# A change to a kernel

A Trainium2 kernel in raw Bass. Each change is traced through the code before it is run; then its result is given, and at the end why.

## The inputs

The reference program's inputs, by name, type and shape:

~~~text
x: float32 [2, 512, 128]
ctx_1024: float32 [2, 32, 128]
mask_BxS2_bk1: bool [2, 32]
mask_BxS2_bk0: bool [2, 32]
L0_xattn_Wq: float32 [128, 128]
L0_xattn_Wk: float32 [128, 128]
L0_xattn_Wv: float32 [128, 128]
L0_xattn_Wo: float32 [128, 128]
L0_ffn_gate_w: float32 [128, 8]
L0_ffn_sh_gate: float32 [128, 256]
L0_ffn_sh_up: float32 [128, 256]
L0_ffn_sh_down: float32 [256, 128]
L0_ffn_rt_gate: float32 [8, 128, 256]
L0_ffn_rt_up: float32 [8, 128, 256]
L0_ffn_rt_down: float32 [8, 256, 128]
L1_xattn_rms_scale: float32 [128]
L1_xattn_q_w: float32 [4, 128, 32]
L1_xattn_kv_w: float32 [2, 1, 128, 32]
L1_xattn_out_w: float32 [4, 32, 128]
L1_ffn_gate_w: float32 [128, 8]
L1_ffn_w1: float32 [8, 128, 512]
L1_ffn_b1: float32 [8, 512]
L1_ffn_w2: float32 [8, 512, 128]
L1_ffn_b2: float32 [8, 128]
~~~

## The kernel

This version passes the check below. Parts that the changes do not touch are left out, as marked.

~~~python
from contextlib import ExitStack
import numpy as np
import concourse.bass as bass
from concourse import mybir
ALU = mybir.AluOpType
ACT = mybir.ActivationFunctionType
F32 = mybir.dt.float32
F16 = mybir.dt.float16
BF16 = mybir.dt.bfloat16
U8 = mybir.dt.uint8
U32 = mybir.dt.uint32
I32 = mybir.dt.int32
AX_X = mybir.AxisListType.X
P = 128
STRIP = P // 2
B, S, D = 2, 512, 128
T = S // P
HALVES = (0, 1), (2, 3)
SC = 32
H0, H1 = 16, 4
HD0, HD1 = D // H0, D // H1
E = 8
I0 = 256
C0 = I0 // P
F1 = 512
C1 = F1 // P
U0 = E + 1
W0C = 2 * I0 + C0 * D
W1C = F1 + C1 * D
WB1, WB2, W1B = W1C, W1C + C1, W1C + C1 + D
LN_EPS, RMS_EPS = 1e-5, 1e-6
MASKED0, MASKED1 = 3.0e38, 2.3819763e38
LATE = 4
WARM = 30
EPS = {"a": LN_EPS, "A": LN_EPS, "b": RMS_EPS * LN_EPS / (1.0 + RMS_EPS), "B": LN_EPS}
RMS_SCALE = (1.0 + RMS_EPS) ** -0.5
STAGES = "aAbB"
MORE = (S - 1) // STRIP, (2 * S - E) // STRIP
STRIPS = tuple(E + m for m in MORE)
J = tuple((n + 1) // 2 for n in STRIPS)
# ... lines 41 to 46 stand in the diff
N0 = 12
VC = HD1 + H0 // T
PA_ = dict(ctxT=0, wkT=64, wvT=192, bm0s=320, bm0=336, wq=352, ident=480, woT=608, _end=736)
PA_KEYS = PA_["wq"]
PB_ = dict(qw=0, kw=128, vw=160, ow=192, rms=320, gate0=321, gate1=329, b1=337, bm1=369, bm1s=373,
           cosk=377, sink=409, iota=441, _end=449)
def two_moe_layers(nc, x, pack_a, pack_b, selectors, b2_rows, rope_q, ctx, masks, w0, w1, out):
    with ExitStack() as stack:
        def sb(name, shape, dt=F32):
            return stack.enter_context(nc.sbuf_tensor(name, shape, dt))
        def sem(name):
            return stack.enter_context(nc.semaphore(name))
        bank = [stack.enter_context(nc.psum_tensor(f"bank{i}", [P, 512], F32)) for i in range(8)]
        X = sb("X", [P, B, T, D])
        pa = sb("pa", [P, PA_["_end"]])
        pb = sb("pb", [P, PB_["_end"]])
        rope = sb("rope", [P, 2, S])
        ctx_sb = sb("ctx_sb", [B * SC, D])
        mask_u8 = sb("mask_u8", [1, 2, B * SC], U8)
        maskb = sb("maskb", [P, 2, B * SC], BF16)
        w1s = sb("w1s", [P, E, W1B])
        w_home = sb("w_home", [P, max((U0 + MORE[0]) * W0C, W0C + RING * W1B)])
        w0s = w_home[:, 0:U0 * W0C].rearrange("p (u c) -> p u c", u=U0)
        wmore0 = w_home[:, U0 * W0C:(U0 + MORE[0]) * W0C].rearrange("p (m c) -> p m c", m=MORE[0])
        wmore1 = w_home[:, W0C:W0C + RING * W1B].rearrange("p (m c) -> p m c", m=RING)
        upper = sb("upper", [P, P], BF16)
        ones = sb("ones", [P, P], BF16)
        lane = sb("lane", [P, P], F16)
# ... lines 75 to 80 left out
        more_no = sb("more_no", [1, MORE[1], E])
# ... lines 82 to 148 left out
        past = sb("past", [1, MORE[1], E])
        owner = sb("owner", [1, MORE[1]])
        owner_i = sb("owner_i", [1, B, MORE[1]], I32)
        rank1 = sb("rank1", [P, T, E])
        sel = sb("sel", [P, T, 4, STRIP])
        nothing = sel[:].rearrange("p t j r -> p (t j r)")
        goal = sb("goal", [P, J[1]], U32)
        late_goal = sb("late_goal", [P, LATE])
        late_token = sb("late_token", [P, LATE])
        late_w = sb("late_w", [P, 4, LATE])
        selT = scores_home[:, 0:LATE]
        xg = sb("xg0", [P, J[1], D]), sb("xg1", [P, J[1], D + 2])
        xT = sb("xT", [P, 3, 2 * P])
        sg = sb("sg", [P, 2, 4 * P])
        hT = sb("hT", [P, 3, C1 * P])
        rows_home = keys_home[:].rearrange("p k b c -> p (k b c)"), PT[:].rearrange("p t c q -> p (t c q)")
        ys = [home[:, 0:J[1] * D].rearrange("p (j d) -> p j d", d=D) for home in rows_home]
        z_rows = [[nc.dram_tensor(f"z_rows{l}{g}", (S, D + 2 if l and g else D), F32, kind="Internal").ap()
                   for g in range(B)] for l in range(2)]
        y_tokens = nc.dram_tensor("y_tokens", (2 * S, D), F32, kind="Internal").ap()
        y_rows = [[nc.dram_tensor(f"y_rows{l}{g}", (J[l] * P, D), F32, kind="Internal").ap() for g in range(B)]
                  for l in range(2)]
        ident = pa[:, PA_["ident"]:PA_["ident"] + P]
        def a_(name, n):
            return pa[:, PA_[name]:PA_[name] + n]
        def b_(name, n):
            return pb[:, PB_[name]:PB_[name] + n]
        def over_rows(ap, n):
            return ap.unsqueeze(1).to_broadcast([ap.shape[0], n, ap.shape[1]])
        def over_cols(ap, n):
            return ap.unsqueeze(2).to_broadcast([ap.shape[0], ap.shape[1], n])
        names = """keys_in pa_in pb_in rope_in ctx_in mask_in ws_in w0_in w1_in z_stored out_stored
            const_set table_set maskb_set zeros_stored kv0_psum kbd0_set v0_set m0_psum m0_set
# ... lines 182 to 188 stand in the diff
            e_psum en_set eT_psum eT_set o0_psum x_in x0_set xc_set xa_set xf_set
            zT_psum zT_set""".split()
        s = {n: sem(n) for n in names}
        s.update({(n, g): sem(f"{n}{g}") for n in batch_names for g in range(B)})
        xg_in = [sem(f"xg_in{j}") for j in range(J[1])]
        yg_in = [sem(f"yg_in{k}") for k in range(2 * T)]
        y_stored = {k: sem(f"y_stored{k[0]}{k[1]}") for k in ((0, 0), (0, 1), (1, 0), (1, 1))}
        def nth(layer, g):
            return layer * B + g + 1
        def width(stage, k):
            n = T if stage in ("s0", "s1") else J[stage[0]]
            return min(2, n - 2 * k)
        def strips(layer, first, n):
            return range(first, min(first + n, STRIPS[layer]))
        def columns0(stage, k):
            return 4 * P if stage in ("s0", "s1") else C0 * STRIP * len(strips(0, 4 * k, 4))
# ... lines 205 to 211 stand in the diff
                return s["down_done"], UNITS[0, 1] + J[0] // 2
            return y_out(PAIRS[1, before // MORE[1]] + (E + before % MORE[1]) // 4)
        def weights(stage, strip):
            layer, g = stage
            if strip < E:
                return w1s[:, strip] if layer else w0s[:, 1 + strip]
            return wmore1[:, ring(g, strip)] if layer else wmore0[:, strip - E]
        def lanes(side):
            return slice(side * STRIP, (side + 1) * STRIP)
        def y_out(q):
            if q < 2:
                return s["yv_set"], q + 1
            if q < 10:
                return s["ya_set"], q - 1
            return s["yv_set"], q - 7
        def x_turned(n):
            return (s["xTa_set"], n + 1) if n < 8 else (s["xTv_set"], n - 7)
        def x_used(n):
            if n < 8:
                return s["up0_psum"], n + 3
            g = int(n >= TURNS[1, 1])
            last = UNITS[1, g] + min(2 * (n - TURNS[1, g]) + 1, J[1] - 1)
            return s["up1_psum"], 2 * (last - N0 + 1)
        def tile_bank(g, t):
            return bank[t + 4 * g]
        GATE, UP, TURNED = bank[0], bank[1], bank[2]
        def up_bank(g, j, half):
# ... lines 239 to 249 left out
        def gathered(layer, g, j):
            return layer + 1 if j < 2 else nth(layer, g) if j < J[0] else g + 1
# ... lines 252 to 257 left out
        def _(sp):
# ... lines 259 to 262 left out
            sp.dma_start(w0s[:, 0], w0[0]).then_inc(s["ws_in"], 16)
            for u in range(1, U0):
                sp.dma_start(w0s[:, u], w0[u]).then_inc(s["w0_in"], 16)
            sp.dma_start(ctx_sb[:], ctx).then_inc(s["ctx_in"], 16)
            def weights_in(e):
                sp.dma_start(w1s[:, e, 0:W1C], w1[e]).then_inc(s["w1_in"], 16)
            def biases_in():
                sp.dma_start(w1s[:, :, WB2:W1B], b2_rows[0:E].unsqueeze(0).to_broadcast([P, E, D])).then_inc(s["w1_in"], 16)
# ... lines 271 to 275 left out
            def rows_out(layer, g):
                if layer and g:
                    sp.wait_ge(s["zf_set", g], 2 * T)
                    sp.wait_ge(s["sc_set"], nth(1, g))
# ... lines 280 to 341 left out
        def _(pool):
# ... lines 343 to 355 left out
            nc.gpsimd.iota(more_no[:], [[1, MORE[1]], [0, E]], base=0, channel_multiplier=0,
# ... lines 357 to 364 left out
            def more_tables():
                nc.gpsimd.tensor_copy(w1s[:, :, WB1:WB2], b_("b1", E * C1).rearrange("p (e c) -> p e c", e=E))
# ... lines 367 to 372 left out
            def power(stage, g, tiles):
                n, first, end = STAGES.index(stage), tiles[0], tiles[-1] + 1
# ... lines 375 to 380 left out
            def rows_ready(layer, g):
                pool.wait_ge(s["z_stored"], 16 * nth(layer, g))
                pool.wait_ge(s["idx_set"], nth(layer, g))
            def gather_rows(layer, g, first, end):
                before = {(0, 1): (0, 0), (1, 0): (0, 1), (1, 1): (1, 0)}.get((layer, g))
                for j in range(first, end):
                    if before and j < J[before[0]]:
                        pool.wait_ge(s["xT_psum"], TURNS[before] + j // 2 + 1)
                    nc.gpsimd.indirect_dma_start(xg[g][:, j, 0:z_rows[layer][g].shape[1]], None, z_rows[layer][g],
                                                 bass.IndirectOffsetOnAxis(ap=idx[:, g, j:j + 1], axis=0)
                                                 ).then_inc(xg_in[j], 16)
            def gather_outputs(layer, g, first, end):
                for k in range(first, end):
# ... lines 394 to 401 left out
                    nc.gpsimd.indirect_dma_start(yg[:, k], None, y_rows[layer][g],
                                                 bass.IndirectOffsetOnAxis(ap=pos[:, g, k:k + 1], axis=0)
                                                 ).then_inc(yg_in[k], 16)
            def scatter_outputs(j):
# ... lines 406 to 409 left out
                nc.gpsimd.indirect_dma_start(y_tokens, bass.IndirectOffsetOnAxis(ap=goal[:, j:j + 1], axis=0), ys[1][:, j],
# ... lines 411 to 495 left out
        def _(act):
# ... lines 497 to 500 left out
            def copy(out_, in_):
                return nc.scalar.activation(out_, in_, ACT.Copy)
            def folded_keys(b):
                act.wait_ge(s["m0_psum"], b + 1)
                copy(M0[:, b], bank[4 + b][:]).then_inc(s["m0_set"], 1)
            def turned_rows0(g, h):
                act.wait_ge(s["zaT_psum", g], h + 1)
                copy(zaT[:, g, 2 * h * P:2 * (h + 1) * P],
# ... lines 509 to 512 left out
            def turned_probs0(g, t):
# ... lines 514 to 516 left out
                copy(PT[:, t].rearrange("p c q -> p (c q)"), tile_bank(g, t)[:]).then_inc(s["pT_set", g], 1)
            def turned_outputs0(g, t):
# ... lines 519 to 521 left out
                copy(eT[:, t], tile_bank(g, t)[:, 2 * P:3 * P]).then_inc(s["eT_set", g], 1)
            def turned_rows(layer, g, h):
                act.wait_ge(s["zT_psum", g], 2 * layer + h + 1)
                if layer:
                    act.wait_ge(s["up0_psum"], UNITS[f"s{g}"] + T // 2)
                copy(zT[:, g, 2 * h * P:2 * (h + 1) * P],
                     half_bank(layer, g, h)[:, 2 * P:4 * P]).then_inc(s["zT_set", g], 1)
            def squash(layer, g):
# ... lines 530 to 532 left out
                else:
                    act.wait_ge(s["top_set"], nth(0, g) * T)
# ... lines 535 to 537 left out
            def context1():
                act.wait_ge(s["context_psum"], 1)
                copy(mnT[:], bank[4][:, 0:B * SC]).then_inc(s["context_copied"], 1)
            def context1_values():
                act.wait_ge(s["context_psum"], 3)
                copy(VW1[:].rearrange("p b d -> p (b d)"), bank[4][:, 0:B * D]).then_inc(s["context_copied"], 1)
            def turned_rows1(g, h):
                act.wait_ge(s["zaT_psum", g], 2 + h + 1)
                copy(zaT[:, g, 2 * h * P:2 * (h + 1) * P],
                     half_bank(1, g, h)[:, 0:2 * P]).then_inc(s["zaT_set", g], 1)
            def exponents1(g, after):
                nc.scalar.preload_act_table(ACT.Exp)
                for h in range(2):
                    act.wait_ge(s["s1_sub"], 2 * g + h + 1)
                    rows = S1[:, 2 * h * H1:2 * (h + 1) * H1]
                    nc.scalar.activation(rows, rows, ACT.Exp).then_inc(s["s1_exp"], 1)
                nc.scalar.preload_act_table(after)
            def turned_probs1(g, h):
                n = 2 * g + h
                act.wait_ge(s["p1T_psum"], n + 1)
                if g:
                    act.wait_ge(s["o1_psum"], h + 1)
                copy(P1T[:, 2 * h:2 * h + 2].rearrange("p t q -> p (t q)"),
                     half_bank(1, g, h)[:, 2 * P:4 * P]).then_inc(s["p1T_set"], 1)
            def silu(stage, k):
                i, c = UNITS[stage] + k, columns0(stage, k)
                act.wait_ge(s["gate_psum"], i + 1)
                if i >= 2:
                    act.wait_ge(s["h0_set"], i - 1)
                nc.scalar.activation(sg[:, i % 2, 0:c], GATE[:, 0:c], ACT.Silu).then_inc(s["silu_set"], 1)
            def gelu(g, j, half):
                i = UNITS[1, g] + j
                if half == 0:
# ... lines 571 to 577 stand in the diff
                        bias = weights((1, g), strip)[:, WB1 + c:WB1 + c + 1]
                        o, side = c % 2 * P, strip % 2 * STRIP
# ... lines 580 to 585 stand in the diff
                if n >= 3:
                    act.wait_ge(*x_used(n - 3))
                copy(xT[:, n % 3, 0:c], TURNED[:, 0:c]).then_inc(s["xTa_set"], 1)
            def blocks_done(g, k):
                q, n = PAIRS[0, g] + k, width((0, g), k)
                act.wait_ge(s["down_done"], UNITS[0, g] + k + 1)
                copy(ys[g][:, 2 * k:2 * k + n].rearrange("p j d -> p (j d)"),
                     y_bank(q)[:, 0:n * P]).then_inc(s["ya_set"], 1)
            folded_keys(0)
            turned_rows0(0, 0)
            turned_rows0(0, 1)
            folded_keys(1)
            turned_rows0(1, 0)
            exponent0(0, 0)
            exponent0(0, 1)
            exponent0(0, 2)
            exponent0(0, 3)
            turned_probs0(0, 0)
            turned_probs0(0, 1)
            turned_probs0(0, 2)
            turned_probs0(0, 3)
            turned_outputs0(0, 0)
            turned_outputs0(0, 1)
            turned_outputs0(0, 2)
            turned_outputs0(0, 3)
            turned_rows0(1, 1)
            exponent0(1, 0)
            exponent0(1, 1)
            exponent0(1, 2)
            turned_rows(0, 0, 0)
            turned_rows(0, 0, 1)
            exponent0(1, 3)
            squash(0, 0)
            turned_probs0(1, 0)
            turned_probs0(1, 1)
            turned_probs0(1, 2)
            nc.scalar.preload_act_table(ACT.Silu)
            turned_probs0(1, 3)
            silu("s0", 0)
            turned_outputs0(1, 0)
            turned_outputs0(1, 1)
            turned_outputs0(1, 2)
            turned_outputs0(1, 3)
# ... lines 629 to 643 stand in the diff
            blocks_done(0, 2)
# ... lines 645 to 650 stand in the diff
            silu((0, 1), 2)
            rows_in(1, 3)
            silu((0, 1), 3)
            context1_values()
            blocks_done(1, 0)
            blocks_done(1, 1)
            turned_rows1(0, 0)
            turned_rows1(0, 1)
            exponents1(0, ACT.Silu)
            turned_probs1(0, 0)
            blocks_done(1, 2)
            blocks_done(1, 3)
            turned_probs1(0, 1)
            silu("s1", 0)
            turned_rows(1, 0, 0)
            turned_rows(1, 0, 1)
            squash(1, 0)
            silu("s1", 1)
# ... lines 669 to 674 stand in the diff
            gelu(0, 1, 1)
            exponents1(1, ACT.Gelu)
# ... lines 677 to 696 stand in the diff
            gelu(0, 9, 1)
            gelu(0, 10, 0)
            gelu(0, 10, 1)
            gelu(0, 11, 0)
# ... lines 701 to 718 stand in the diff
            gelu(1, 8, 1)
            gelu(1, 9, 0)
            gelu(1, 9, 1)
            gelu(1, 10, 0)
            gelu(1, 10, 1)
            gelu(1, 11, 0)
            gelu(1, 11, 1)
        @block.vector
        def _(dve):
            v = nc.vector
            def tables():
                dve.wait_ge(s["table_set"], 1)
                v.tensor_scalar(upper[:], lane[:], lane_of[:], None, ALU.is_gt)
            def statistics(stage, g, tiles):
                n = STAGES.index(stage)
                for t in tiles:
                    v.bn_stats(st[:, g, t], X[:, g, t]).then_inc(s["ln_stats", g], 1)
                for t in tiles:
                    dve.wait_ge(s["ln_stats", g], n * T + t + 1)
                    v.bn_aggr(mv[:, g, n, t], st[:, g, t]).then_inc(s["ln_aggr", g], 1)
                first, end = tiles[0], tiles[-1] + 1
                dve.wait_ge(s["ln_aggr", g], n * T + end)
                v.tensor_scalar(ve[:, g, n, first:end], mv[:, g, n, first:end, 1], EPS[stage], None,
                                ALU.add).then_inc(s["ln_var", g], len(tiles))
            def normalise(stage, g, tiles, out_):
                n = STAGES.index(stage)
                dve.wait_ge(s["ln_rstd", g], n * T + tiles[-1] + 1)
                for t in tiles:
                    v.tensor_scalar(out_[:, t], X[:, g, t], mv[:, g, n, t, 0:1], rstd[:, g, n, t:t + 1], ALU.subtract,
                                    ALU.mult).then_inc(s["za_set" if stage in "ab" else "zf_set", g], 1)
# ... lines 749 to 838 left out
            def route_top(layer, g, h):
                if (layer, g) == (0, 0):
                    dve.wait_ge(s["pb_in"], 16)
                n = (nth(layer, g) - 1) * T + 2 * h
                dve.wait_ge(s["lg_psum"], 2 * (nth(layer, g) - 1) + h + 1)
# ... lines 844 to 849 left out
            def route_choice(layer, g):
                n = nth(layer, g)
# ... lines 852 to 866 left out
            def scaled_rows(g):
                dve.wait_ge(s["th_set"], nth(0, g))
# ... lines 869 to 871 left out
            def select_first(layer):
                dve.wait_ge(s["table_set"], 4)
                dve.wait_ge(s["rank_psum"], nth(layer, 0))
# ... lines 875 to 883 left out
            def route_place(layer, g):
                n, kt = nth(layer, g), TOPK[layer] * T
# ... lines 886 to 927 left out
            def route_rows(layer, g):
                n = nth(layer, g)
# ... lines 930 to 936 left out
            def late_weights():
                dve.wait_ge(s["idx_set"], 4)
                v.tensor_copy(late_goal[:], goal[:, J[1] - LATE:J[1]])
                v.tensor_copy(late_token[:], idx[:, 1, J[1] - LATE:J[1]]).then_inc(s["late_step"], 1)
                for j in range(J[1] - LATE, J[1]):
                    dve.wait_ge(xg_in[j], 16 * gathered(1, 1, j))
                w = [xg[1][:, J[1] - LATE:J[1], D + k] for k in range(2)]
                dve.wait_ge(s["late_step"], 1)
                v.scalar_tensor_tensor(late_w[:, 0], late_goal[:], float(S), w[0], ALU.is_lt, ALU.mult)
                v.scalar_tensor_tensor(late_w[:, 1], late_goal[:], float(S), w[1], ALU.is_ge, ALU.mult
                                       ).then_inc(s["late_step"], 1)
                dve.wait_ge(s["late_step"], 2)
                v.scalar_tensor_tensor(late_w[:, 2], late_goal[:], float(2 * S), late_w[:, 1], ALU.is_lt, ALU.mult
                                       ).then_inc(s["late_step"], 1)
                dve.wait_ge(s["late_step"], 3)
                v.tensor_tensor(late_w[:, 3], late_w[:, 0], late_w[:, 2], ALU.add).then_inc(s["late_step"], 1)
            def select_late(j):
                m = j - (J[1] - LATE)
                dve.wait_ge(s["late_step"], 4)
                v.tensor_scalar(selT[:, m], token_row[:].rearrange("p t q -> p (t q)"), late_token[:, m:m + 1],
                                late_w[:, 3, m:m + 1], ALU.is_equal, ALU.mult).then_inc(s["selT_set"], 1)
            def route_more(layer, g):
                n, m = nth(layer, g), MORE[layer]
                ends = run[0:1, OVER:E * OVER + 1:OVER]
                v.tensor_tensor(past[:, 0:m], over_rows(ends, m), more_no[:, 0:m], ALU.is_le).then_inc(s["owner_step"], 1)
                dve.wait_ge(s["owner_step"], 3 * n - 2)
                v.reduce_sum(owner[:, 0:m], past[:, 0:m], AX_X).then_inc(s["owner_step"], 1)
# ... lines 964 to 985 stand in the diff
                if g:
                    v.tensor_scalar(ZW[:, :, D], th[:], 0.5, 0.5, ALU.mult, ALU.add)
                    v.tensor_scalar(ZW[:, :, D + 1], th[:], -0.5, 0.5, ALU.mult, ALU.add)
                v.tensor_scalar(sc[:, g, 1], th[:], -0.5, 0.5, ALU.mult, ALU.add).then_inc(s["sc_set"], 1)
            def hidden(stage, k):
                i, c = UNITS[stage] + k, columns0(stage, k)
                dve.wait_ge(s["silu_set"], i + 1)
                dve.wait_ge(s["up0_psum"], i + 1)
                if i >= 3:
                    dve.wait_ge(s["down_done"], i - 2)
                v.tensor_tensor(hT[:, i % 3, 0:c], sg[:, i % 2, 0:c], UP[:, 0:c], ALU.mult).then_inc(s["h0_set"], 1)
            def shared_done(g, k):
                q = PAIRS[f"s{g}"] + k
                dve.wait_ge(s["down_done"], UNITS[f"s{g}"] + k + 1)
                rows = X[:, g, 2 * k:2 * k + 2].rearrange("p t d -> p (t d)")
                v.tensor_tensor(rows, rows, y_bank(q)[:, 0:2 * P], ALU.add
                                ).then_inc(s["yv_set"], 1)
            def rows_in(g, k):
                n, c = TURNS[1, g] + k, P * width((1, g), k)
                dve.wait_ge(s["xT_psum"], n + 1)
                dve.wait_ge(*x_used(n - 3))
                v.tensor_copy(xT[:, n % 3, 0:c], TURNED[:, 0:c]).then_inc(s["xTv_set"], 1)
            def blocks_done(g, k):
                q = PAIRS[1, g] + k
                dve.wait_ge(s["down_done"], UNITS[1, g] + 2 * k + 2)
                dve.wait_ge(y_stored[0, g], 16 * J[0] // 2)
                for side in range(2):
                    rows, here = lanes(side), strips(1, 4 * k, 4)[side::2]
                    slots_ = [strip if strip < E else ring(g, strip) for strip in here]
                    home = w1s if here[0] < E else wmore1
                    step = 2 if slots_ == [slots_[0], slots_[0] + 2] else 1
                    for first in range(0, len(here), step):
# ... lines 1018 to 1032 left out
            def rotate(g, h):
                n = 2 * g + h
                dve.wait_ge(s["q_psum"], n + 1)
                dve.wait_ge(s["rope_in"], 16)
                if g:
                    dve.wait_ge(s["l1_psum"], h + 1)
# ... lines 1039 to 1042 left out
                last.then_inc(s["q_set"], 1)
            def less_maximum1(g, h):
                n = 2 * g + h
                dve.wait_ge(s["l1_psum"], n + 1)
                scores = half_bank(1, g, h)[:, 0:2 * P].rearrange("p (n s) -> p n s", s=SC)
                rows = slice(2 * h * H1, 2 * (h + 1) * H1)
                v.reduce_max(mx1[:, rows], scores, AX_X).then_inc(s["mx1_set"], 1)
                dve.wait_ge(s["mx1_set"], n + 1)
                if g:
                    dve.wait_ge(s["p1T_psum"], h + 1)
                v.tensor_tensor(S1[:, rows], scores, over_cols(mx1[:, rows], SC), ALU.subtract).then_inc(s["s1_sub"], 1)
            def normalise1(g, h):
                n = 2 * g + h
                rows = slice(2 * h * H1, 2 * (h + 1) * H1)
                dve.wait_ge(s["s1_exp"], n + 1)
                v.reduce_sum(sm1[:, rows], S1[:, rows], AX_X).then_inc(s["sums1_step"], 1)
                dve.wait_ge(s["sums1_step"], 2 * n + 1)
                v.reciprocal(rs1[:, rows], sm1[:, rows]).then_inc(s["sums1_step"], 1)
                dve.wait_ge(s["sums1_step"], 2 * n + 2)
                v.tensor_tensor(S1[:, rows], S1[:, rows], over_cols(rs1[:, rows], SC), ALU.mult).then_inc(s["p1_norm"], 1)
# ... lines 1063 to 1115 left out
            attended0(0, 3)
            statistics_A(0, 1)
            less_maximum0(1, 2)
            normalise_A(0, 0)
            normalise_A(0, 1)
            less_maximum0(1, 3)
            route_top(0, 0, 0)
            route_top(0, 0, 1)
            route_choice(0, 0)
            scaled_rows(0)
            route_place(0, 0)
            normalise0(1, 0)
            normalise0(1, 1)
            normalise0(1, 2)
            route_rows(0, 0)
            select_first(0)
            hidden("s0", 0)
            normalise0(1, 3)
            context_norm()
            attended0(1, 0)
            attended0(1, 1)
            attended0(1, 2)
            statistics_A(1, 0)
            attended0(1, 3)
            hidden("s0", 1)
            statistics_A(1, 1)
            shared_done(0, 0)
            normalise_A(1, 0)
# ... lines 1144 to 1153 stand in the diff
            scaled_rows(1)
            route_place(0, 1)
# ... lines 1156 to 1177 stand in the diff
            combine0(0, 0)
            combine0(0, 1)
            normalise_b(0, 0)
            normalise_b(0, 1)
            hidden((0, 1), 3)
            rotate(0, 0)
            rotate(0, 1)
            less_maximum1(0, 0)
            less_maximum1(0, 1)
            normalise1(0, 0)
            normalise1(0, 1)
            attended1(0, 0)
            attended1(0, 1)
            normalise_B(0, 0)
            normalise_B(0, 1)
            hidden("s1", 0)
            route_top(1, 0, 0)
            route_top(1, 0, 1)
            route_choice(1, 0)
            select_first(1)
            hidden("s1", 1)
            route_place(1, 0)
            shared_done(1, 0)
            shared_done(1, 1)
            route_rows(1, 0)
            rows_in(0, 0)
            combine0(1, 0)
            combine0(1, 1)
            normalise_b(1, 0)
            normalise_b(1, 1)
            route_more(1, 0)
            route_weights(0)
            rotate(1, 0)
            rotate(1, 1)
            rows_in(0, 1)
            less_maximum1(1, 0)
            less_maximum1(1, 1)
# ... lines 1215 to 1279 stand in the diff
            combine1(1, 2)
            combine1(2, 3)
            combine1(3, 4)
            select_late(8)
            select_late(9)
            select_late(10)
            select_late(11)
            blocks_done(1, 4)
            combine1(4, 5)
            blocks_done(1, 5)
            combine1(5, 6)
            combine1(6, 7)
            combine1(7, 8)
            combine_tokens(0)
            combine_tokens(1)
            results(0)
            results(1)
        @block.tensor
        def _(pe):
            mm, tr = nc.tensor.matmul, nc.tensor.transpose
            def warm():
                pe.wait_ge(s["const_set"], 1)
                for _ in range(WARM):
                    mm(bank[6][:, 0:P], ones[:], ones[:], start=True, stop=True)
            def keys():
                pe.wait_ge(s["const_set"], 1)
                pe.wait_ge(s["keys_in"], 16)
# ... lines 1307 to 1378 left out
            def rank(layer, g):
                n = nth(layer, g)
# ... lines 1381 to 1390 left out
            def inverse(layer, g):
                n, kt = nth(layer, g), TOPK[layer] * T
# ... lines 1393 to 1425 left out
            def queries(g, h):
# ... lines 1427 to 1430 left out
                last.then_inc(s["q_psum"], 1)
            def scores1(g, h):
                pe.wait_ge(s["q_set"], 2 * g + h + 1)
# ... lines 1434 to 1439 left out
                last.then_inc(s["l1_psum"], 1)
            def probs1(g, h):
                pe.wait_ge(s["p1_norm"], 2 * g + h + 1)
# ... lines 1443 to 1467 left out
                    pe.wait_ge(s["zs_set"], 1)
                pe.wait_ge(s["sel_set"], layer + 1)
                rows = ZF if layer else ZS
                for t in range(T):
                    for side in range(2):
                        last = mm(TURNED[lanes(side), 0:2 * P], rows[:, 0, t, lanes(side)],
                                  sel[:, t].rearrange("p j r -> p (j r)"), start=t == 0, stop=t == T - 1)
                last.then_inc(s["xT_psum"], 1)
            def combine_late(j):
                pe.wait_ge(*y_out(PAIRS[1, 1] + j // 2))
                pe.wait_ge(s["selT_set"], j - (J[1] - LATE) + 1)
                for t in range(T):
                    last = mm(bank[4][:, t * D:(t + 1) * D], selT[:, j - (J[1] - LATE), t * P:(t + 1) * P], ys[1][:, j],
                              start=j == J[1] - LATE and t == 0, stop=j == J[1] - 1 and t == T - 1)
                if j == J[1] - 1:
                    last.then_inc(s["late_psum"], 1)
            def rows_of(stage, strip):
                return xT[:, (TURNS[stage] + strip // 4) % 3, strip % 4 * STRIP:(strip % 4 + 1) * STRIP]
            def products0(home, stage, k, first):
                if stage in ("s0", "s1"):
                    for m in range(2):
                        rows = zT[:, int(stage[1]), (2 * k + m) * P:(2 * k + m + 1) * P]
                        for c in range(C0):
                            for side in range(2):
                                at = first + c * P + side * STRIP
                                last = mm(home[lanes(side), (2 * m + c) * P:(2 * m + c + 1) * P], w0s[:, 0, at:at + STRIP],
                                          rows, start=True, stop=True)
# ... lines 1495 to 1501 stand in the diff
                            last = mm(home[lanes(side), (2 * m + c) * STRIP:(2 * m + c + 1) * STRIP],
                                      weights(stage, strip)[:, at:at + STRIP], rows_of(stage, strip), start=True, stop=True)
                return last
            def gates0(stage, k):
                i = UNITS[stage] + k
                if stage in ("s0", "s1"):
                    if k == 0:
                        pe.wait_ge(s["ws_in"], 16)
                        pe.wait_ge(s["zT_set", int(stage[1])], 2)
                else:
                    pe.wait_ge(*x_turned(TURNS[stage] + k))
                    if k == 0:
                        pe.wait_ge(s["w0_in"], 16 * E)
                if i:
                    pe.wait_ge(s["silu_set"], i)
                else:
                    pe.wait_ge(s["oh_set"], 1)
                products0(GATE, stage, k, 0).then_inc(s["gate_psum"], 1)
            def ups0(stage, k):
                i = UNITS[stage] + k
                if i:
                    pe.wait_ge(s["h0_set"], i)
                products0(UP, stage, k, I0).then_inc(s["up0_psum"], 1)
            def downs0(stage, k):
                i, q = UNITS[stage] + k, PAIRS[stage] + k
                if q >= 2:
                    pe.wait_ge(*y_out(q - 2))
                else:
                    pe.wait_ge(s["x0_set", q], T)
                pe.wait_ge(s["h0_set"], i + 1)
                for m in range(2):
                    for c in range(C0):
                        if stage in ("s0", "s1"):
                            sides = [(side, (2 * m + c) * P + side * STRIP, w0s[:, 0]) for side in range(2)]
                        else:
                            sides = [(strip % 2, (2 * (strip - 4 * k) + c) * STRIP, weights(stage, strip))
                                     for strip in strips(0, 4 * k + 2 * m, 2)]
                        for side, o, w in sides:
                            last = mm(y_bank(q)[lanes(side), m * P:(m + 1) * P], hT[:, i % 3, o:o + STRIP],
                                      w[:, 2 * I0 + c * D:2 * I0 + (c + 1) * D], start=c == 0, stop=c == C0 - 1)
                last.then_inc(s["down_done"], 1)
            def up1(g, j, half):
                i = UNITS[1, g] + j
                here = strips(1, 2 * j, 2)
                if half == 0:
                    pe.wait_ge(*x_turned(TURNS[1, g] + j // 2))
# ... lines 1548 to 1554 stand in the diff
                    pe.wait_ge(s["h1_set"], C1 * (i - N0 - (2 if g and j else 1)) + 2 * half + 2)
                for c in (2 * half, 2 * half + 1):
                    for strip in here:
                        o = c % 2 * P + strip % 2 * STRIP
                        for side in range(2):
                            at = c * P + side * STRIP
                            last = mm(up_bank(g, j, half)[lanes(side), o:o + STRIP], weights((1, g), strip)[:, at:at + STRIP],
                                      rows_of((1, g), strip), start=True, stop=True)
                last.then_inc(s["up1_psum"], 1)
            def down1(g, j):
                i, q = UNITS[1, g] + j, PAIRS[1, g] + j // 2
                if j % 2 == 0:
                    pe.wait_ge(*y_out(q - 2))
                for c in range(C1):
                    pe.wait_ge(s["h1_set"], C1 * (i - N0) + c + 1)
                    for strip in strips(1, 2 * j, 2):
                        o = c * P + strip % 2 * STRIP
                        last = mm(y_bank(q)[lanes(strip % 2), j % 2 * P:(j % 2 + 1) * P], hT[:, i % 3, o:o + STRIP],
                                  weights((1, g), strip)[:, F1 + c * D:F1 + (c + 1) * D], start=c == 0, stop=c == C1 - 1)
                last.then_inc(s["down_done"], 1)
            warm()
            keys()
            values()
            fold_keys(0)
            turn_rows0(0, 0)
            fold_keys(1)
            turn_rows0(0, 1)
            scores0(0, 0)
# ... lines 1583 to 1855 left out
~~~

## The check

Each version is built for the chip and then run in the instruction-level simulator with its race detector on. The run must end, and the outputs must be finite and agree with the reference within bounds. A version can fail by a data race, a semaphore race, a deadlock, NaN or inf, wrong values, a read of memory that it has not written, or a refusal by the build. The simulator fills memory that was never written with NaN and refuses most reads of bytes that still belong to an earlier tile.

## Change 1, to the kernel above

~~~diff
--- before.py
+++ after.py
@@ -41,6 +41,7 @@
 TOPK = 1, 2
 OVER = S // STRIP - 1
 RING = 12
+BY_ACT = 2, 5, 8, 11, 14
 UNITS = {"s0": 0, (0, 0): 2, (0, 1): 6, "s1": 10, (1, 0): 12, (1, 1): 24}
 PAIRS = {"s0": 0, (0, 0): 2, (0, 1): 6, "s1": 10, (1, 0): 12, (1, 1): 18}
 TURNS = {(0, 0): 0, (0, 1): 4, (1, 0): 8, (1, 1): 14}
@@ -182,7 +183,7 @@
             context_step mn_set context_psum context_copied rms1_set wts1_set kr_step kvbd1_set
             mx0_set rs0_set lg_psum top_set ix_set oh_parts oh_set th_set sc_set zs_set df_set
             rank_psum place_step block_set row_set inv_psum idx_set
-            owner_step wmore_set q_psum q_set l1_psum mx1_set s1_sub s1_exp sums1_step p1_norm
+            owner_step w0more_set w1a_set w1v_set q_psum q_set l1_psum mx1_set s1_sub s1_exp sums1_step p1_norm
             p1T_psum p1T_set o1_psum rank1_set sel_set goal_set late_step selT_set y_scattered late_psum result_set
             xT_psum xTa_set xTv_set gate_psum up0_psum up1_psum silu_set h0_set h1_set down_done ya_set yv_set""".split()
         batch_names = """tokens_in ln_stats ln_aggr ln_var ln_rstd za_set zf_set zaT_psum zaT_set s_psum s_sub s_exp pT_psum pT_set
@@ -205,7 +206,11 @@
         def ring(g, strip):
             return (g * MORE[1] + strip - E) % RING
         def more_set(layer, g, strip):
-            return (layer * B * MORE[0] + g * MORE[layer]) + strip - E + 1
+            k = strip - E
+            if layer == 0:
+                return s["w0more_set"], g * MORE[0] + k + 1
+            same = [n for n in range(MORE[1]) if (n in BY_ACT) == (k in BY_ACT)]
+            return s["w1a_set" if k in BY_ACT else "w1v_set"], g * len(same) + same.index(k) + 1
         def ring_free(g, k):
             before = g * MORE[1] + k - RING
             if before < 0:
@@ -571,7 +576,8 @@
                     act.wait_ge(s["down_done"], i - 2)
                 here = strips(1, 2 * j, 2)
                 if here[-1] >= E and half == 0:
-                    act.wait_ge(s["wmore_set"], more_set(1, g, here[-1]))
+                    for strip in here:
+                        act.wait_ge(*more_set(1, g, strip))
                 act.wait_ge(s["up1_psum"], 2 * (i - N0) + half + 1)
                 for c in (2 * half, 2 * half + 1):
                     for strip in here:
@@ -580,6 +586,22 @@
                         last = nc.scalar.activation(hT[:, i % 3, c * P + side:c * P + side + STRIP],
                                                     up_bank(g, j, half)[:, o + side:o + side + STRIP], ACT.Gelu, bias=bias)
                     last.then_inc(s["h1_set"], 1)
+            def weights_more(layer, g, k):
+                act.wait_ge(s["owner_step"], 3 * nth(layer, g))
+                if layer == 0:
+                    act.wait_ge(s["w0_in"], 16 * E)
+                    if g:
+                        act.wait_ge(s["down_done"], UNITS[0, 0] + (E + k) // 4 + 1)
+                else:
+                    act.wait_ge(s["w1_in"], 16 * (E + 1))
+                    act.wait_ge(*ring_free(g, k))
+                e = act.value_load(owner_i[0:1, g, k:k + 1], min_val=0, max_val=E - 1)
+                if layer == 0:
+                    copy(wmore0[:, k], w0s[:, 1:U0][:, bass.ds(e, 1)].rearrange("p a c -> p (a c)")
+                         ).then_inc(s["w0more_set"], 1)
+                else:
+                    copy(wmore1[:, ring(g, E + k)], w1s[:, bass.ds(e, 1)].rearrange("p a c -> p (a c)")
+                         ).then_inc(s["w1a_set"], 1)
             def rows_in(g, k):
                 n, c = TURNS[0, g] + k, P * width((0, g), k)
                 act.wait_ge(s["xT_psum"], n + 1)
@@ -629,15 +651,26 @@
             rows_in(0, 0)
             silu("s0", 1)
             silu((0, 0), 0)
+            weights_more(0, 0, 0)
+            weights_more(0, 0, 1)
+            weights_more(0, 0, 2)
+            weights_more(0, 0, 3)
             turned_rows(0, 1, 0)
             turned_rows(0, 1, 1)
             rows_in(0, 1)
             squash(0, 1)
             rows_in(0, 2)
             silu((0, 0), 1)
+            weights_more(0, 0, 4)
+            weights_more(0, 0, 5)
+            weights_more(0, 0, 6)
             silu((0, 0), 2)
             rows_in(0, 3)
             silu((0, 0), 3)
+            weights_more(0, 1, 0)
+            weights_more(0, 1, 1)
+            weights_more(0, 1, 2)
+            weights_more(0, 1, 3)
             blocks_done(0, 0)
             blocks_done(0, 1)
             context1()
@@ -645,6 +678,9 @@
             rows_in(1, 0)
             blocks_done(0, 3)
             silu((0, 1), 0)
+            weights_more(0, 1, 4)
+            weights_more(0, 1, 5)
+            weights_more(0, 1, 6)
             rows_in(1, 1)
             rows_in(1, 2)
             silu((0, 1), 1)
@@ -669,6 +705,7 @@
             nc.scalar.preload_act_table(ACT.Gelu)
             gelu(0, 0, 0)
             gelu(0, 0, 1)
+            weights_more(1, 0, 2)
             turned_rows1(1, 0)
             turned_rows1(1, 1)
             gelu(0, 1, 0)
@@ -677,20 +714,24 @@
             turned_probs1(1, 0)
             gelu(0, 2, 0)
             gelu(0, 2, 1)
+            weights_more(1, 0, 5)
             turned_probs1(1, 1)
             gelu(0, 3, 0)
             gelu(0, 3, 1)
             gelu(0, 4, 0)
             gelu(0, 4, 1)
+            weights_more(1, 0, 8)
             turned_rows(1, 1, 0)
             turned_rows(1, 1, 1)
             squash(1, 1)
             gelu(0, 5, 0)
             gelu(0, 5, 1)
+            weights_more(1, 0, 11)
             gelu(0, 6, 0)
             gelu(0, 6, 1)
             gelu(0, 7, 0)
             gelu(0, 7, 1)
+            weights_more(1, 0, 14)
             gelu(0, 8, 0)
             gelu(0, 8, 1)
             gelu(0, 9, 0)
@@ -701,18 +742,23 @@
             gelu(0, 11, 1)
             gelu(1, 0, 0)
             gelu(1, 0, 1)
+            weights_more(1, 1, 2)
             gelu(1, 1, 0)
             gelu(1, 1, 1)
+            weights_more(1, 1, 5)
             gelu(1, 2, 0)
             gelu(1, 2, 1)
             gelu(1, 3, 0)
             gelu(1, 3, 1)
+            weights_more(1, 1, 8)
             gelu(1, 4, 0)
             gelu(1, 4, 1)
             gelu(1, 5, 0)
             gelu(1, 5, 1)
+            weights_more(1, 1, 11)
             gelu(1, 6, 0)
             gelu(1, 6, 1)
+            weights_more(1, 1, 14)
             gelu(1, 7, 0)
             gelu(1, 7, 1)
             gelu(1, 8, 0)
@@ -964,22 +1010,13 @@
                 dve.wait_ge(s["owner_step"], 3 * n - 1)
                 v.tensor_scalar(owner_i[:, g, 0:m], owner[:, 0:m], float(E - 1), None,
                                 ALU.min).then_inc(s["owner_step"], 1)
-            def weights_more(layer, g, k):
-                dve.wait_ge(s["owner_step"], 3 * nth(layer, g))
-                if layer == 0:
-                    dve.wait_ge(s["w0_in"], 16 * E)
-                    if g:
-                        dve.wait_ge(s["down_done"], UNITS[0, 0] + (E + k) // 4 + 1)
-                else:
-                    dve.wait_ge(s["w1_in"], 16 * (E + 1))
-                    dve.wait_ge(*ring_free(g, k))
+            def weights_more(g, k):
+                dve.wait_ge(s["owner_step"], 3 * nth(1, g))
+                dve.wait_ge(s["w1_in"], 16 * (E + 1))
+                dve.wait_ge(*ring_free(g, k))
                 e = dve.value_load(owner_i[0:1, g, k:k + 1], min_val=0, max_val=E - 1)
-                if layer == 0:
-                    v.tensor_copy(wmore0[:, k], w0s[:, 1:U0][:, bass.ds(e, 1)].rearrange("p a c -> p (a c)")
-                                  ).then_inc(s["wmore_set"], 1)
-                else:
-                    v.tensor_copy(wmore1[:, ring(g, E + k)], w1s[:, bass.ds(e, 1)].rearrange("p a c -> p (a c)")
-                                  ).then_inc(s["wmore_set"], 1)
+                v.tensor_copy(wmore1[:, ring(g, E + k)], w1s[:, bass.ds(e, 1)].rearrange("p a c -> p (a c)")
+                              ).then_inc(s["w1v_set"], 1)
             def route_weights(g):
                 dve.wait_ge(s["th_set"], nth(1, g))
                 v.tensor_scalar(sc[:, g, 0], th[:], 0.5, 0.5, ALU.mult, ALU.add)
@@ -1144,10 +1181,6 @@
             normalise_A(1, 1)
             hidden((0, 0), 0)
             route_more(0, 0)
-            weights_more(0, 0, 0)
-            weights_more(0, 0, 1)
-            weights_more(0, 0, 2)
-            weights_more(0, 0, 3)
             route_top(0, 1, 0)
             route_top(0, 1, 1)
             route_choice(0, 1)
@@ -1156,22 +1189,12 @@
             hidden((0, 0), 1)
             shared_done(0, 1)
             route_rows(0, 1)
-            weights_more(0, 0, 4)
-            weights_more(0, 0, 5)
-            weights_more(0, 0, 6)
             hidden((0, 0), 2)
             context_rows()
             hidden((0, 0), 3)
             route_more(0, 1)
             context_weights()
-            weights_more(0, 1, 0)
-            weights_more(0, 1, 1)
             hidden((0, 1), 0)
-            weights_more(0, 1, 2)
-            weights_more(0, 1, 3)
-            weights_more(0, 1, 4)
-            weights_more(0, 1, 5)
-            weights_more(0, 1, 6)
             hidden((0, 1), 1)
             context_keys()
             hidden((0, 1), 2)
@@ -1215,65 +1238,55 @@
             normalise1(1, 0)
             normalise1(1, 1)
             rows_in(0, 2)
-            weights_more(1, 0, 0)
-            weights_more(1, 0, 1)
+            weights_more(0, 0)
+            weights_more(0, 1)
             attended1(1, 0)
             attended1(1, 1)
-            weights_more(1, 0, 2)
             normalise_B(1, 0)
             normalise_B(1, 1)
-            weights_more(1, 0, 3)
+            weights_more(0, 3)
             blocks_done(0, 0)
             rows_in(0, 3)
             blocks_done(0, 1)
             rows_in(0, 4)
-            weights_more(1, 0, 4)
-            weights_more(1, 0, 5)
-            weights_more(1, 0, 6)
-            weights_more(1, 0, 7)
+            weights_more(0, 4)
+            weights_more(0, 6)
+            weights_more(0, 7)
             route_top(1, 1, 0)
             route_top(1, 1, 1)
             route_choice(1, 1)
             route_weights(1)
             route_place(1, 1)
             blocks_done(0, 2)
-            weights_more(1, 0, 8)
-            weights_more(1, 0, 9)
-            weights_more(1, 0, 10)
-            weights_more(1, 0, 11)
+            weights_more(0, 9)
+            weights_more(0, 10)
             route_rows(1, 1)
             rows_in(0, 5)
             blocks_done(0, 3)
-            weights_more(1, 0, 12)
-            weights_more(1, 0, 13)
-            weights_more(1, 0, 14)
+            weights_more(0, 12)
+            weights_more(0, 13)
             route_more(1, 1)
             rows_in(1, 0)
             blocks_done(0, 4)
             rows_in(1, 1)
-            weights_more(1, 1, 0)
-            weights_more(1, 1, 1)
+            weights_more(1, 0)
+            weights_more(1, 1)
             blocks_done(0, 5)
             rows_in(1, 2)
-            weights_more(1, 1, 2)
-            weights_more(1, 1, 3)
+            weights_more(1, 3)
             blocks_done(1, 0)
-            weights_more(1, 1, 4)
-            weights_more(1, 1, 5)
-            weights_more(1, 1, 6)
-            weights_more(1, 1, 7)
+            weights_more(1, 4)
+            weights_more(1, 6)
+            weights_more(1, 7)
             rows_in(1, 3)
             blocks_done(1, 1)
             combine1(0, 1)
-            weights_more(1, 1, 8)
-            weights_more(1, 1, 9)
-            weights_more(1, 1, 10)
-            weights_more(1, 1, 11)
+            weights_more(1, 9)
+            weights_more(1, 10)
             rows_in(1, 4)
             blocks_done(1, 2)
-            weights_more(1, 1, 12)
-            weights_more(1, 1, 13)
-            weights_more(1, 1, 14)
+            weights_more(1, 12)
+            weights_more(1, 13)
             late_weights()
             rows_in(1, 5)
             blocks_done(1, 3)
@@ -1495,7 +1508,7 @@
                     return last
                 for m, strip in enumerate(strips(0, 4 * k, 4)):
                     if strip >= E and first == 0:
-                        pe.wait_ge(s["wmore_set"], more_set(0, stage[1], strip))
+                        pe.wait_ge(*more_set(0, stage[1], strip))
                     for c in range(C0):
                         for side in range(2):
                             at = first + c * P + side * STRIP
@@ -1548,7 +1561,8 @@
                 if j == 0 and half == 0:
                     pe.wait_ge(s["w1_in"], 16 * (E + 1))
                 if here[-1] >= E and half == 0:
-                    pe.wait_ge(s["wmore_set"], more_set(1, g, here[-1]))
+                    for strip in here:
+                        pe.wait_ge(*more_set(1, g, strip))
                 if i == N0:
                     pe.wait_ge(s["h0_set"], N0)
                 else:
~~~

### Trace

**Step 1. The diff, hunk by hunk.**
- Constants: `BY_ACT = 2, 5, 8, 11, 14` is new.
- Names: `wmore_set` becomes `w0more_set`, `w1a_set`, `w1v_set`.
- `more_set` now returns a semaphore and a value, with a sub-count per engine for layer 1.
- `gelu`: its wait on one strip becomes a wait on each strip of `here`.
- ACT gets `weights_more(layer, g, k)`, writing `wmore0` or `wmore1` by an activation copy, with reads at a register offset.
- ACT sequence, layer 0: (0,0) copies 0-3 follow `silu((0, 0), 0)`, and 4-6 follow `silu((0, 0), 1)`. (0,1) copies 0-3 follow `silu((0, 0), 3)`, and 4-6 follow `silu((0, 1), 0)`.
- ACT sequence, layer 1: copies 2, 5, 8, 11, 14 of both batches go between gelus.
- DVE `weights_more(g, k)` keeps layer 1 only and increments `w1v_set`. The layer 0 calls and the BY_ACT calls leave the DVE sequence.
- PE: `products0` and `up1` wait through the new `more_set`.

**Step 2. Sizes and counts.** `MORE` is (511//64, 1016//64) = (7, 15), so `STRIPS` is (15, 23) and `J` is (8, 12). For layer 0 `more_set` gives g*7 + k + 1, and ACT issues g=0 k=0..6 and then g=1 k=0..6, so value 8 belongs to (1, k=0). For layer 1, `BY_ACT` holds 5 of the 15. With k=5, `same.index` is 1, so g=0 gives 2 and g=1 gives 5+1+1 = 7. The DVE list is 0,1,3,4,6,7,9,10,12,13, ten per batch. The calls left on DVE are exactly those, in that order. The counts match the waits.

**Step 3. Is the new ACT operand legal?** `copy` is an activation of F32 SBUF to F32 SBUF on 128 partitions, with W0C = 512 + 256 = 768 elements for layer 0. ScalarE may read and write SBUF. The source has its offset in the free dimension. `e` comes from `owner_i`, written by `route_more` and covered by `owner_step` >= 3*nth. Copy is filler in every table set by the Trainium skill's ScalarE page. Nothing is wrong here.

**Step 4. ACT, first layer 0 block.** `weights_more(0,0,0)` waits `owner_step` >= 3. On DVE, `route_more(0, 0)` stands after `hidden((0, 0), 0)`, which waits `silu_set` >= 3. That is given by `silu((0, 0), 0)`, which ACT issues before the copies. `w0_in` >= 128 depends on SP loads. Does any printed wait loop back to a later ACT instruction? In the printed waits none does; the PE issue order is left out, so no more is claimed.

**Step 5. ACT, copies 4-6 of (0,0).** These wait `owner_step` >= 3 and `w0_in` only. PE unit k=2 uses strips 8..11, needing `w0more_set` >= 4. k=3 uses 12..14, needing 7. Both values are reached before `silu((0, 0), 2)`, so those silus are not cut off from their producers.

**Step 6. ACT, copies 0-3 of (0,1).** First wait: `owner_step` >= 6. `route_more(0, 1)` follows `hidden((0, 0), 3)` on DVE, needing `silu_set` >= 6 from `silu((0, 0), 3)`, which is earlier on ACT. `context_rows` stands before it and its lines are left out. No conclusion is drawn from that body.

Second wait, since g = 1: `act.wait_ge(s["down_done"], UNITS[0, 0] + (E + k) // 4 + 1)`. With k=0 this is 2 + 8//4 + 1 = 5. The fifth `down_done` increment is that of unit i=4, i.e. `downs0((0, 0), 2)`, because s0 gives units 0 and 1, and (0,0) gives 2, 3, 4, 5. Who lets that one run?

**Step 7. The downs of unit 4.** There q = `PAIRS[0, 0]` + 2 = 4. The code is `if q >= 2: pe.wait_ge(*y_out(q - 2))`, so `y_out(2)`. Since 2 is not below 2 and is below 10, it returns `s["ya_set"], q - 1`, which is (`ya_set`, 1). PE therefore needs `ya_set` >= 1 before the matmuls of unit 4.

`ya_set` is incremented in the ACT function `blocks_done(g, k)`, for the eight layer 0 pairs q = 2..9. The first is `blocks_done(0, 0)`, with q=2. In the new ACT order the lines are:

`silu((0, 0), 3)`, `weights_more(0, 1, 0)` to `weights_more(0, 1, 3)`, `blocks_done(0, 0)`, `blocks_done(0, 1)`, `context1()`.

So the first `ya_set` increment stands behind the wait for `down_done` >= 5 on the same queue.

**Step 8. Could another path raise `down_done` to 5?** Its increments are the last matmul of each `downs0` and `down1`. A later unit would have to run before unit 4. `downs0` of unit 5 has q=5 and waits `y_out(3)` = (`ya_set`, 2), which is stronger. (0,1) units have q >= 6 and wait `ya_set` >= 3 or more. s1 units have q = 10 and 11, so `y_out(8)` asks `ya_set` >= 7. Layer 1 starts at q=12, whose `y_out(10)` asks `yv_set` >= 3. That third value would come from `shared_done(1, 0)`, after s1's downs. None can come early. Units 0 to 3 give at most 4: units 2 and 3 have q=2,3 and wait `y_out(0)` and `y_out(1)` on `yv_set` 1 and 2, supplied by DVE `shared_done(0, 0)` and `(0, 1)`.

Could an earlier ACT call raise `ya_set`? The ACT sequence before this point is printed, and holds no `blocks_done`. The other users of `ya_set` are waits through `y_out`.

**Step 9. The cycle in the old version.** Formerly these copies were on DVE after `context_weights()`, so ACT went straight from `silu((0, 0), 3)` to `blocks_done(0, 0)`, needing only `down_done` >= 3. Then `ya_set` became 1, PE ran unit 4, and DVE's wait of 5 was met. The wait survived the move, but its new queue is the one that feeds it.

**Step 10. The other places.** (0,1) copies 4-6 need `down_done` >= 2+3+1 = 6. Unit 5 needs `ya_set` >= 2 from `blocks_done(0, 1)`, which precedes them, so these would be sound. Layer 1 k=2 uses `ring_free` with before = 2-12 < 0, asking `down_done` >= 6+4 = 10, all layer 0 expert units; by `gelu(0, 0, 1)` this is reached. In `gelu`, waiting for each strip of `here` covers both producers, since strips (9,10) for example are k=1 by DVE and k=2 by ACT.

**Step 11. Weighing.** ACT waits for `down_done` 5, PE waits for `ya_set` 1, and `ya_set` 1 is issued later on ACT. Timing and routing data play no part, and the cycle does not rest on left-out lines. DVE stops in turn once it needs unit 4's result or later silus. The forecast is a deadlock at `weights_more(0, 1, 0)` in the ACT sequence, before any output is stored.

Verdict before the run: it deadlocks (chance of passing: 2 in 100).

### Result

The version deadlocked.

~~~text
DeadlockException: Deadlock detected!
simulate(): machine quiescent with 5 timeline(s) still parked — deadlock:
  Core 0: ACT waits for PE, PE waits for ACT.
  Core 0: ACT is stuck at I-681 (TensorLoad, kernel.py:598): down_done (Sem177) is 4 and must be >= 5. PE I-3155 (Matmult, kernel.py:1553) would add 1, but comes 8 instructions after I-3147, where PE is stuck; 31 more instructions would add to it.
  Core 0: PE is stuck at I-3147 (EventSemaphore, just before kernel.py:1553): ya_set (Sem178) is 0 and must be >= 1. ACT I-762 (Activation, kernel.py:507) would add 1, but comes 23 instructions after I-681, where ACT is stuck; 7 more instructions would add to it.
  Core 0: DVE is stuck at I-1752 (EventSemaphore, just before kernel.py:1033): silu_set (Sem174) is 6 and must be >= 7. ACT I-776 (Activation, kernel.py:572) would add 1, but comes 31 instructions after I-681, where ACT is stuck; 5 more instructions would add to it.
  Core 0: PL is stuck at I-224 (EventSemaphore, just before kernel.py:407): y_stored00 (Sem252) is 0 and must be >= 64. SP I-76 (DMACopy, kernel.py:297) would add 16, but SP is stuck at it; 3 more instructions would add to it.
  Core 0: SP is stuck at I-76 (DMACopy, kernel.py:297): ya_set (Sem178) is 0 and must be >= 1. ACT I-762 (Activation, kernel.py:507) would add 1, but comes 23 instructions after I-681, where ACT is stuck; 7 more instructions would add to it.
~~~

## Trying a fix

Steps 6 to 8 found it: I-681 on ACT waits for `down_done` 5 (at 4), PE at I-3147 for `ya_set` 1 (at 0), and I-762 stands behind I-681. A repair puts the four copies behind `blocks_done(0, 2)`, which itself waits for `down_done` 5.

~~~diff
--- before.py
+++ after.py
@@ -668,12 +668,12 @@
             rows_in(0, 3)
             silu((0, 0), 3)
+            blocks_done(0, 0)
+            blocks_done(0, 1)
+            context1()
+            blocks_done(0, 2)
             weights_more(0, 1, 0)
             weights_more(0, 1, 1)
             weights_more(0, 1, 2)
             weights_more(0, 1, 3)
-            blocks_done(0, 0)
-            blocks_done(0, 1)
-            context1()
-            blocks_done(0, 2)
             rows_in(1, 0)
             blocks_done(0, 3)
~~~

`blocks_done(0, 0)` can now raise `ya_set`, so unit 4 runs. At their new place the copies meet `down_done` 5 already, and their order and counts are unchanged. Copies 4 to 6 follow `blocks_done(0, 3)`, which already waits for 6. The remaining risk is the layer 1 copies, never reached so far: `weights_more(1, 1, 14)` needs `yv_set` 13, and the PE order behind it is left out. A pass is more likely than not. Chance of passing: 84 in 100.

The patched version passed the check.

The pass confirms that the reorder cures the fault: every copy and every wait is kept, and the layer 1 copies, which the forecast left open, also ran through. The patched version was not run on a chip. By the printed waits only `blocks_done(0, 0)` had to come first to break this cycle; the patch puts the four copies three calls further back on the same queue and adds no wait.

## Why change 1 failed

A wait moved to another in-order queue must not stand ahead of an increment that it needs. Before the change it stood on DVE, so ACT could go on to `blocks_done(0, 0)`, which needs only `down_done` >= 3.

The rule comes from the code and the message. The Trainium skill's PSUM page says ScalarE's queue is strict FIFO and matmuls run in program order, so a chip would hang too (not run).

The trace in hindsight. The trace's forecast was right, and by the real cause. Step 7 decided it, together with step 8, which showed that no other unit can raise `down_done` to 5 first.

Step 10 is false in "strips (9,10) for example": `strips(1, 2 * j, 2)` starts at an even strip, so 9 pairs with 8 and 10 with 11. The first mixed pair is (10, 11), k=2 by ACT and k=3 by DVE. Its finding that copies 4-6 are sound holds: the patched version left them in place and passed. Step 6 calls the `down_done` wait the second; it is the third, after the one for `w0_in`, and its count of 5 holds.

Step 6 left `context_rows` open and step 4 left the PE order open because their lines are left out. The failing run passed both places: DVE had come as far as its wait for `silu_set` 7 in `hidden((0, 1), 0)`, which follows `context_rows()`, and ACT had got through the first two blocks of copies.

To carry over. When work that carries a semaphore wait moves to another in-order queue, follow that wait back through the engine that meets it, and check that nothing it needs is issued later on the new queue.
